# A change to a kernel

A Trainium2 kernel in Tile. Each change is traced through the code before it is run; then its result is given, and at the end why.

## The inputs

From the reference program:

~~~python
kernel_name = 'mk_conv_attn_hybrid_d2_conv_nchw256_b1f00c'
~~~

The reference program's inputs, by name, type and shape:

~~~text
x: float32 [4, 256, 64, 64]
L0_conv_w_in: float32 [256, 256]
L0_conv_w_out: float32 [256, 256]
L0_conv_w_gate: float32 [256, 256]
L0_conv_b_gate: float32 [256]
L0_conv_ln_g: float32 [256]
L0_conv_ln_b: float32 [256]
L0_conv_m_in_w: float32 [1024, 256]
L0_conv_m_conv_w: float32 [512, 4]
L0_conv_m_conv_b: float32 [512]
L0_conv_m_xproj_w: float32 [48, 512]
L0_conv_m_dt_w: float32 [512, 16]
L0_conv_m_dt_b: float32 [512]
L0_conv_m_Alog: float32 [512, 16]
L0_conv_m_D: float32 [512]
L0_conv_m_out_w: float32 [256, 512]
L1_attn_W_in: float32 [1160, 256]
L1_attn_conv_w: float32 [640, 4]
L1_attn_conv_b: float32 [640]
L1_attn_dt_bias: float32 [8]
L1_attn_A_log: float32 [8]
L1_attn_Dp: float32 [8]
L1_attn_gnorm_w: float32 [512]
L1_attn_norm_w: float32 [256]
L1_attn_W_out: float32 [256, 512]
L1_ffn_gate_w: float32 [256, 8]
L1_ffn_gate_b: float32 [8]
L1_ffn_w1: float32 [8, 256, 1024]
L1_ffn_b1: float32 [8, 1024]
L1_ffn_w2: float32 [8, 1024, 256]
L1_ffn_b2: float32 [8, 256]
~~~

## The kernel

This version passes the check below. Parts that the changes do not touch are left out, as marked.

~~~python
from bisect import insort
from contextlib import ExitStack
from heapq import heappop, heappush
import numpy as np
import concourse.bass as bass
import concourse.tile as tile
from concourse import mybir
from concourse.masks import make_identity
from concourse._compat import with_exitstack
F32 = mybir.dt.float32
U32 = mybir.dt.uint32
AF = mybir.ActivationFunctionType
ALU = mybir.AluOpType
AX = mybir.AxisListType
PSUM = bass.MemoryType.PSUM
DRAM = bass.MemoryType.DRAM
P = 128
T = 256
Q = 128
NS = T // Q
C = 256
DI = 512
KC = C // P
KD = DI // P
NST = 16
SQ = 4
R = P // SQ
NG = DI // R
DTR = 16
NH = 8
HD = 64
N2 = 64
TAPS = 4
DTK = 32
NE = 8
FF = 1024
KF = FF // P
FRONT0 = -25
# ... lines 39 to 45 stand in the diff
    @property
    def shape(self):
        return self.like.shape
    def _then(self, step, like, box=None):
        return Part(self.root, self.steps + (step,), like, box or self.box)
    def __getitem__(self, key):
# ... lines 52 to 64 left out
    def to_broadcast(self, shape):
        return self._then(lambda t: t.to_broadcast(shape), np.broadcast_to(self.like, shape))
    def partition_broadcast(self, n):
        return self._then(lambda t: t.partition_broadcast(n), np.broadcast_to(self.like[None], (n, *self.like.shape)))
    def rearrange(self, how, **sizes):
        return self._then(lambda t: t.rearrange(how, **sizes), self.like)
# ... lines 71 to 95 left out
        self.seq, self.engine, self.slot, self.step = seq, engine, slot, step
        self.calls, self.weight, self.lag = [], 0.0, 0.0
# ... lines 98 to 103 left out
class Plan:
# ... lines 105 to 112 left out
    def tile(self, make, shape, ring, depth, psum=False):
        return Part(Root(ring, depth, make, psum), (), np.broadcast_to(np.float32(0), shape), None)
    def fixed(self, ap):
# ... lines 116 to 118 left out
    def slot(self, n, step=0):
        self.now, self.step = n + step, step
    def note(self, engine, weight, f, args, kw, outs, ins, join=None, lag=0.0, port=False, ride=False):
        op = self.ops[-1] if join is not None and self.open == (join, self.now) else None
        if op is None:
            op = Op(len(self.ops), engine, self.now, self.step)
            self.ops.append(op)
        self.open = (join, self.now) if join is not None else None
        op.calls.append((f, args, kw))
        op.weight += weight
        op.lag = max(op.lag, lag)
        op.port, op.ride = op.port or port, op.ride or ride
        for parts, writes in ((ins, False), (outs, True)):
            for p in parts:
                if not isinstance(p, Part):
                    continue
                root = p.root
                if root not in op.roots:
                    op.roots.append(root)
                    root.left += 1
                    root.first = root.first or op
                for other, wrote, box in root.seen:
                    if other is not op and (writes or wrote) and p.meets(box):
                        op.deps.add(other)
                if writes and p.box is None:
                    root.seen.clear()
                root.seen.append((op, writes, p.box))
        return op
    @staticmethod
    def width(p):
        n = 1
        for d in p.shape[1:]:
            n *= d
        return n
    @staticmethod
    def on_sbuf(p):
# ... lines 155 to 164 stand in the diff
        self.note("ACT", w, self.nc.scalar.activation, (out, src, func), kw, (out,), (src, *kw.values()))
    def copy(self, out, src):
        self.note("ACT", 0.2 + self.width(out) / 1200, self.nc.scalar.copy, (out, src), {}, (out,), (src,))
    def acts(self, weight, calls):
        key = object()
        for f, args, out, src in calls:
            self.note("ACT", weight, f, args, {}, (out,) if out is not None else (), (src,), join=key)
    def dve(self, name, *args, **kw):
        out, *rest = (*args, *kw.values())
        tensors = [a for a in rest if isinstance(a, Part) or hasattr(a, "ap")]
        n = max(self.width(a) for a in (out, *tensors))
        port = len([a for a in tensors if self.on_sbuf(a) and self.width(a) > 1]) > 1
        if name == "tensor_tensor_scan":
            n, port = 2 * n, False
        op = self.note("DVE", 0.14 + n / 960, getattr(self.nc.vector, name), args, kw, (out,), rest, port=port)
        op.scan = name == "tensor_tensor_scan"
# ... lines 181 to 190 stand in the diff
        def f(out, rows, src):
            return self.nc.gpsimd.indirect_dma_start(
                out=out,
                out_offset=bass.IndirectOffsetOnAxis(ap=rows, axis=0),
                in_=src,
                in_offset=None,
# ... lines 197 to 203 stand in the diff
            op.missing = len(op.deps)
            for d in op.deps:
                d.users.append(op)
            op.ready = 0.0
        waiting = {e: [] for e in engines}
        could = {e: [] for e in engines}
        free = dict.fromkeys(engines, 0.0)
        port = {"DVE": 0.0, "POOL": 0.0}
        rings, queues, events = {}, {}, [0.0]
        for op in sorted(self.ops, key=lambda o: (o.slot, o.seq), reverse=True):
# ... lines 214 to 216 left out
        for op in self.ops:
            if not op.missing:
                heappush(waiting[op.engine], (0.0, op.seq, op))
# ... lines 220 to 231 left out
        while done < len(self.ops):
# ... lines 233 to 238 left out
            for e in engines:
# ... lines 240 to 263 left out
                if e == "DVE":
                    scan = op if op.scan else None
                    before, last = last, op
# ... lines 267 to 275 left out
                for u in op.users:
# ... lines 277 to 281 left out
                    if not u.missing:
                        heappush(waiting[u.engine], (u.ready, u.seq, u))
# ... lines 284 to 298 left out
def tile_conv_attn_hybrid(ctx: ExitStack, tc: tile.TileContext, a: dict, out: bass.AP, cap: int, st: int):
    nc = tc.nc
    mm = nc.tensor.matmul
    act = nc.scalar.activation
    tt = nc.vector.tensor_tensor
    ts = nc.vector.tensor_scalar
    x = a["x"]
    NB, _, L = x.shape
    NCH = L // T
    NT = NB * L
    NSLOT = NE * cap
    names = iter(range(10**9))
    def nm(s):
        return f"{s}_{next(names)}"
    const = ctx.enter_context(tc.tile_pool(name="const", bufs=1))
    dram1 = ctx.enter_context(tc.tile_pool(name="dram1", bufs=1, space=DRAM))
    tok_d = dram1.tile([NT, C], F32, name="tok_d")
    buf_d = dram1.tile([NSLOT + st, ROW], F32, name="buf_d")
    ident = const.tile([P, P], F32, name="ident")
# ... lines 318 to 324 left out
    one_c = column(1.0)
    eps5_c = column(1e-5)
    EPS = 1.1920928955078125e-07
    epsb_c = column(EPS * 1e-5)
    def mixers(es):
        wp = es.enter_context(tc.tile_pool(name="weights", bufs=1))
        dram2 = es.enter_context(tc.tile_pool(name="dram2", bufs=3, space=DRAM))
        wk = es.enter_context(tc.tile_pool(name="work", bufs=1))
        pw = es.enter_context(tc.tile_pool(name="pw", bufs=1, space=PSUM))
        pu = es.enter_context(tc.tile_pool(name="pu", bufs=1, space=PSUM))
        py_p = es.enter_context(tc.tile_pool(name="py", bufs=1, space=PSUM))
        def load(name, eng=nc.sync):
            src = a[name]
            t = wp.tile(list(src.shape), F32, name=f"w_{name}", tag=f"w_{name}")
            eng.dma_start(t, src)
            return t
        def bank_a():
            return pw.tile([P, 512], F32, name=nm("bank_a"), tag="a", bufs=2)
        w_in = load("w_in")
        w_gate = load("w_gate")
        b_gate = load("b_gate")
        ln_g = load("ln_g")
        ln_b = load("ln_b")
        m_in = load("m_in_w")
        m_cw = load("m_conv_w")
        m_cb = load("m_conv_b")
        m_xp = load("m_xproj_w")
        m_dtw = load("m_dt_w")
        dt_one = load("dt_one")
        neg_a0 = load("m_Alog")
        m_d = load("m_D")
        m_out = load("m_out_w")
# ... lines 357 to 363 stand in the diff
        s_cbbc = load("conv_b_bc", nc.scalar)
        s_dtb = load("dt_bias", nc.scalar)
        neg_a1 = load("A_log", nc.scalar)
# ... lines 367 to 381 stand in the diff
            return t
        mean_c = filled(1.0 / C, [P, P], "mean_c")
        ones = filled(1.0, [P, P], "ones")
        def mask(name, base, cm, step):
            t = wp.tile([P, P], F32, name=name, tag=name)
            nc.gpsimd.affine_select(
                out=t, in_=ones, pattern=[[step, P]], compare_op=ALU.is_ge, fill=0.0, base=base, channel_multiplier=cm
# ... lines 389 to 395 stand in the diff
            t = wp.tile([rows, n, rows], F32, name=name, tag=name)
# ... lines 397 to 403 stand in the diff
        tt(sum4, ident[:, :R], ident[:, R : 2 * R], ALU.add)
        for i in range(2, SQ):
            tt(sum4, sum4, ident[:, i * R : (i + 1) * R], ALU.add)
        def taps(scales, name):
            t = wp.tile([P, NG, R], F32, name=name, tag=name)
            for g in range(NG):
                nc.gpsimd.tensor_scalar(t[:, g], sum4, scales[:, g : g + 1], None, ALU.mult)
# ... lines 411 to 413 left out
        pt_s = bank_a()
        w_nat = wk.tile([P, KC, C], F32, name="w_nat", tag="sq", bufs=1)
# ... lines 416 to 421 left out
        pt_s = bank_a()
# ... lines 423 to 431 left out
        nc.scalar.copy(w_gate, pt_s.rearrange("p (k g) -> p k g", k=KC))
        w_cen = wp.tile([P, KC, C], F32, name="w_cen", tag="w_cen")
        w_mean = wp.tile([P, KC], F32, name="w_mean", tag="w_mean")
        for k in range(KC):
            nc.vector.tensor_reduce(w_mean[:, k : k + 1], w_in[:, k], AX.X, ALU.add)
        ts(w_mean, w_mean, -1.0 / C, None, ALU.mult)
        for k in range(KC):
            ts(w_cen[:, k], w_in[:, k], w_mean[:, k : k + 1], None, ALU.add)
        w_res = w_in
# ... lines 441 to 446 stand in the diff
            for k in range(KC):
                mm(pt_s[:, o : o + 1], m_in[:, k, o * P : (o + 1) * P], ln_b[:, k : k + 1], start=k == 0, stop=k == KC - 1)
        nc.scalar.copy(m_inb, pt_s[:, : 2 * KD])
        for k in range(KC):
            ts(m_in[:, k], m_in[:, k], ln_g[:, k : k + 1], None, ALU.mult)
        g_cen = g_w
        pt_s = bank_a()
        for k in range(KC):
# ... lines 455 to 460 stand in the diff
        nc.gpsimd.iota(
            base_slot, pattern=[[cap, NE]], base=0, channel_multiplier=0, allow_small_or_imprecise_dtypes=True
        )
        n_slots = wp.tile([P, NS], F32, name="n_slots", tag="n_slots")
# ... lines 465 to 471 stand in the diff
        )
        SETS = "natural_log_exp_and_others"
        nc.scalar.preload_act_table_set(SETS)
        r = Plan(tc)
        def work(shape, tag, bufs=1):
            return r.tile(lambda: wk.tile(shape, F32, name=nm(tag), tag=tag, bufs=bufs), shape, tag, bufs)
        def bank(pool, tag, bufs):
            def get(*shape):
                make = lambda: pool.tile([P, *shape], F32, name=nm(tag), tag=tag, bufs=bufs)
                return r.tile(make, [P, *shape], tag, bufs, psum=True)
            return get
        bank_a, bank_b, bank_c = bank(pw, "a", 2), bank(pw, "b", 1), bank(pw, "c", 2)
        bank_u = bank(pu, "ub", 1)
        bank_y = bank(py_p, "py", 1)
        def scratch(shape, tag):
            return r.tile(lambda: dram2.tile(shape, F32, name=nm(tag), tag=tag), shape, tag, 3)
        dests = r.fixed(dest_all)
        routed = r.fixed(buf_d)
        def load_x(k_, tag):
# ... lines 491 to 498 stand in the diff
            r.act(dst, src, AF.Ln, bias=eps, scale=scale)
            r.act(dst, dst, AF.Exp, scale=-0.5)
        def over_channels(t):
            return t[:, None, :].to_broadcast([P, KC, T])
        def halo(raw, tag, first):
            if first:
                r.gps("memset", raw[:, :, : TAPS - 1], 0.0)
            else:
                r.gps("tensor_copy", raw[:, :, : TAPS - 1], carry[tag])
        def keep(raw, tag):
            tail = work([raw.shape[0], raw.shape[1], TAPS - 1], f"tail_{tag}", 2)
            r.gps("tensor_copy", tail, raw[:, :, T:])
# ... lines 511 to 517 left out
        def tapped(d, j):
            t = work([P, SQ, T], "raw4", 3)
            for k in range(TAPS):
                r.dma(
                    "SP",
                    t[k * R : (k + 1) * R],
                    d[j * SQ : (j + 1) * SQ, :, k : k + T].rearrange("g c l -> c g l"),
                )
            return t
        def convolve(raw4, weights, j, dst, bias, get):
            pi = get(T)
            for i in range(SQ):
                r.mm(pi[i * R : (i + 1) * R], weights[:, j * SQ + i], raw4[:, i], start=True, stop=True)
            r.act(dst, pi, AF.Identity, bias=bias[:, j : j + 1])
# ... lines 532 to 540 stand in the diff
            xin = load_x(k_, "xin")
            k_.at(FRONT0 + 1)
            pc = bank_a(KC, T)
            for m in range(KC):
                for k in range(KC):
                    r.mm(pc[:, m], w_cen[:, k, m * P : (m + 1) * P], xin[:, k], start=k == 0, stop=k == KC - 1)
            sq = work([P, KC, T], "sq", 1)
            r.act(sq, pc, AF.Square)
            k_.pre0 = pre0 = work([P, KC + 2 * KD, T], "pre0")
            pg = bank_a(KC, T)
# ... lines 551 to 556 left out
            pv = bank_a(T)
            for k in range(KC):
                r.mm(pv, mean_c, sq[:, k], start=k == 0, stop=k == KC - 1)
            rstd = work([P, T], "rstd", 2)
# ... lines 561 to 565 left out
            for half in range(2):
                k_.at(FRONT0 + 3 + half)
                for mp in range(2):
# ... lines 569 to 574 left out
                    for m in range(2):
                        j = mp * 2 + m
                        o = half * KD + j
                        dst = raw[:, j, TAPS - 1 :] if half == 0 else pre0[:, KC + j]
                        r.act(dst, pi[:, m], AF.Identity, bias=m_inb[:, o : o + 1])
# ... lines 580 to 582 left out
            for j in range(KD):
                k_.at(FRONT0 + 5 + j)
                part = tapped(d, j)
                k_.at(FRONT0 + 7 + j)
                convolve(part, taps_m, j, pre0[:, KC + KD + j], m_cb, bank_a)
        def mid0(k_):
            pre0 = k_.pre0
# ... lines 590 to 610 stand in the diff
            dt = work([P, KD, T], "mid", 3)
            for mp in range(2):
                pp = bank_a(2, T)
                for m in range(2):
                    j = mp * 2 + m
                    r.mm(pp[:, m], m_dtw[:, j * P : (j + 1) * P], dbl[: DTR + 1], start=True, stop=True)
                r.act(e[:, mp * 2 : mp * 2 + 2], pp, AF.Abs)
                r.act(dt[:, mp * 2 : mp * 2 + 2], pp, AF.Relu)
            k_.at(MID0 + 3)
            r.act(e, e, AF.Exp, scale=-1.0)
            r.act(w, e, AF.Identity, bias=one_c)
# ... lines 622 to 642 left out
        def scan(k_):
# ... lines 644 to 646 left out
            for f in range(SQ):
                k_.at(f - AHEAD)
                t = work([P, 2, T], "bc4", SQ + 1)
                for q in range(SQ):
                    for s in range(2):
                        r.dma("SP", t[q * R : (q + 1) * R, s], k_.bc_d[s, f * SQ + q, :].partition_broadcast(R))
                bc4.append(t)
            for j in range(KD):
                both = []
                for name, src in (("dt4", k_.dt_d), ("u4", k_.u_d)):
                    k_.at(j * SQ - AHEAD)
                    t = work([P, SQ, T], name, 2)
                    for q in range(SQ):
                        r.dma(
                            "SP", t[q * R : (q + 1) * R], src[j * SQ : (j + 1) * SQ].rearrange("g c l -> c g l")
# ... lines 662 to 672 stand in the diff
                    r.gps("tensor_tensor", e0, e0, k_.prev.hlast[:, sl], ALU.mult)
                for f in range(SQ):
                    u = j * SQ + f
                    bc = bc4[f]
                    k_.at(u - 1)
                    da = decay_tile()
                    for q in range(SQ):
                        r.act(da[:, q, 1:], dt4[:, q, 1:], AF.Exp, scale=neg_a0[:, j * SQ + q, f : f + 1])
                    k_.at(u)
                    ub = bank_u(SQ, T)
                    r.tt(ub, u4, bc[:, 0, None, :].to_broadcast([P, SQ, T]), ALU.mult)
                    if later:
                        r.tt(ub[:, :, 0], ub[:, :, 0], e0[:, :, f], ALU.add)
                    h = work([P, SQ, T], "h", 3)
                    r.dve("tensor_tensor_scan", h.flat(), da.flat(), ub.flat(), 0.0, ALU.mult, ALU.add)
                    k_.at(u + 1)
                    r.copy(k_.hlast[:, sl, f], h[:, :, T - 1])
                    p = work([P, SQ, T], "p", 2)
                    r.gps("tensor_tensor", p, h, bc[:, 1, None, :].to_broadcast([P, SQ, T]), ALU.mult, ride=True)
                    k_.at(u + 2)
# ... lines 693 to 712 stand in the diff
            z = work([P, KC, T], "z")
            r.dma("SP", z, k_.z_d.rearrange("k p l -> p k l"))
            k_.at(TAIL)
            po = bank_b(KC, T)
# ... lines 717 to 758 stand in the diff
            halo(rbc, "rbc", first)
            k_.at(TAIL + 4)
            for mp in range(2):
                pi = bank_b(2, T)
                for m in range(2):
                    o = DI + (mp * 2 + m) * P
                    for k in range(KC):
                        r.mm(pi[:, m], s_in[:, k, o : o + P], xn[:, k], start=k == 0, stop=k == KC - 1)
                r.copy(raw[:, mp * 2 : mp * 2 + 2, TAPS - 1 :], pi)
            keep(raw, "raw1")
            d = to_taps(raw, "raw1_d")
            k_.at(TAIL + 5)
            pi = bank_b(T)
            o = 2 * DI
            for k in range(KC):
                r.mm(pi, s_in[:, k, o : o + P], xn[:, k], start=k == 0, stop=k == KC - 1)
# ... lines 775 to 788 stand in the diff
                pi = bank_b(2, T)
                for m in range(2):
                    o = (mp * 2 + m) * P
                    for k in range(KC):
                        r.mm(pi[:, m], s_in[:, k, o : o + P], xn[:, k], start=k == 0, stop=k == KC - 1)
                r.copy(pre1[:, mp * 2 : mp * 2 + 2], pi)
            k_.at(TAIL + 6)
            e = work([P, NS, NH], "de", 2)
            w = work([P, NS, NH], "dw", 2)
            r.act(e, v, AF.Abs)
            r.act(e, e, AF.Exp, scale=-1.0)
            r.act(w, e, AF.Identity, bias=one_c)
# ... lines 801 to 820 left out
        def ssd(k_):
            sz = k_.pre1[:, :KD]
# ... lines 823 to 839 left out
            for s in range(NS):
# ... lines 841 to 876 left out
                po = bank_c(KD, Q)
# ... lines 878 to 887 left out
                r.tt(sz[:, :, sl], sz[:, :, sl], po, ALU.mult)
                ph = bank_c(hh, HD)
# ... lines 890 to 892 left out
                r.tt(new, state, hend[:, :, None].to_broadcast([P, hh, HD]), ALU.mult)
                r.tt(new, new, ph, ALU.add)
                carry["state"] = new
            k_.at(SSD + 7)
            k_.sq = work([P, KD, T], "cum")
            r.act(k_.sq, sz, AF.Square)
        def back1(k_):
# ... lines 900 to 941 stand in the diff
                return t[:, :, None].to_broadcast([P, NS, NE])
            def along(t):
                return t[:, None].to_broadcast([P, NS, NE])
            ex = small("ex")
            r.tt(ex, pl, rstd.to_broadcast([P, NS, NE]), ALU.mult)
            r.tt(ex, ex, along(g_b), ALU.add)
            red = work([P, 5, NS], "red", 2)
            top, den, best, pos, slot = (red[:, i] for i in range(5))
            r.dve("tensor_reduce", top, ex, AX.X, ALU.max)
            r.tt(ex, ex, per(top), ALU.subtract)
            hot = work([P, NS, NE], "hot", 2)
            r.dve("scalar_tensor_tensor", hot, ex, 0.0, along(rank), ALU.is_equal, ALU.mult)
            r.act(ex, ex, AF.Exp)
            k_.at(BACK + 3)
# ... lines 956 to 962 stand in the diff
                r.gps("memset", seen[:, 0], 0.0)
            else:
                r.gps("tensor_tensor", seen[:, 0], carry["seen"][:, NS - 1], carry["hot"][:, NS - 1], ALU.add)
            for s in range(1, NS):
# ... lines 967 to 985 stand in the diff
        n_clear = 16
        for i in range(n_clear):
            r.slot(2 * i)
            k = NSLOT // n_clear // P
            dst = buf_d[i * P * k : (i + 1) * P * k, :].rearrange("(p k) w -> p k w", p=P)
            r.dma("SP", dst, blank[:, None].to_broadcast([P, k, ROW]), lag=12.0, also=routed)
        dst = buf_d[NSLOT:].rearrange("(p k) w -> p k w", p=P)
        r.dma("SP", dst, blank[:, None].to_broadcast([P, st // P, ROW]), lag=12.0, also=routed)
        lag = 2
        for i in range(len(chunks) + lag):
            one = chunks[i] if i < len(chunks) else None
            two = chunks[i - lag] if i >= lag else None
            if one:
                front0(one)
            todo = []
            if one:
                one.at(MID0)
                todo.append(one.pre0)
            if two:
                two.at(SSD - 1)
# ... lines 1006 to 1012 stand in the diff
            if one:
                for stage in (mid0, scan, tail0, front1):
                    stage(one)
            if two:
                ssd(two)
                back1(two)
        seen = work([P, NS, NE], "seen", 2)
        r.gps("tensor_tensor", seen[:, 0], carry["seen"][:, NS - 1], carry["hot"][:, NS - 1], ALU.add)
        total = bank_c(NE)
        r.mm(total, ones, seen[:, 0], start=True, stop=True)
        r.copy(r.fixed(counts), total)
        r.issue()
    def experts(es):
        wp = es.enter_context(tc.tile_pool(name="expert_w", bufs=3))
        wk = es.enter_context(tc.tile_pool(name="expert_work", bufs=2))
        pt_p = es.enter_context(tc.tile_pool(name="pt", bufs=2, space=PSUM))
        ph_p = es.enter_context(tc.tile_pool(name="ph", bufs=4, space=PSUM))
        po_p = es.enter_context(tc.tile_pool(name="po", bufs=2, space=PSUM))
# ... lines 1031 to 1034 left out
        def line(shape, name, dt=F32):
            return cp.tile([P, *shape], dt, name=name, tag=name)
        def iota(shape, name, pattern, cm=0):
# ... lines 1038 to 1042 left out
        one = line([NE], "one")
# ... lines 1044 to 1079 left out
        W1, W2 = KC * FF, KF * C
        for i in range(nblk):
            w = wp.tile([P, W1 + W2 + KF + C], F32, name=nm("w"), tag="w")
            gather(w, a["w_exp"], w_at[:, i : i + 1], NE * P)
            w1 = w[:, :W1].rearrange("p (k f) -> p k f", k=KC)
            w2 = w[:, W1 : W1 + W2].rearrange("p (k d) -> p k d", k=KF)
            b1 = w[:, W1 + W2 : W1 + W2 + KF]
            b2 = w[:, W1 + W2 + KF :]
            rows = wk.tile([P, nj, ROW], F32, name=nm("rows"), tag="rows", bufs=4)
            for j in range(nj):
# ... lines 1090 to 1098 stand in the diff
                for j in range(nj):
                    nc.tensor.transpose(pt[:, k, j * P : (j + 1) * P], tn[:, j, k * P : (k + 1) * P], ident)
            nc.vector.tensor_copy(xt, pt)
            hid = wk.tile([P, KF, st], F32, name=nm("hid"), tag="hid")
            for f in range(KF):
                ph = ph_p.tile([P, st], F32, name=nm("ph"), tag="ph")
                for k in range(KC):
                    mm(ph, w1[:, k, f * P : (f + 1) * P], xt[:, k], start=k == 0, stop=k == KC - 1)
                if f % 4 != 3:
                    act(hid[:, f], ph, AF.Relu, bias=b1[:, f : f + 1])
                else:
                    ts(hid[:, f], ph, b1[:, f : f + 1], 0.0, ALU.add, ALU.max)
            y = wk.tile([P, nj, C], F32, name=nm("y"), tag="y")
            fixed = wk.tile([P, nj, C], F32, name=nm("fixed"), tag="fixed")
            ok = wk.tile([P, nj, C], U32, name=nm("ok"), tag="ok", bufs=1)
            po = po_p.tile([P, nj, C], F32, name=nm("po"), tag="po")
            for j in range(nj):
                for f in range(KF):
# ... lines 1117 to 1129 stand in the diff
                    out_offset=bass.IndirectOffsetOnAxis(ap=number[:, j : j + 1], axis=0),
                    in_=fixed[:, j],
                    in_offset=None,
                    bounds_check=NT - 1,
                    oob_is_err=False,
                )
    def turn(es):
        wk = es.enter_context(tc.tile_pool(name="out_work", bufs=6))
        pt_p = es.enter_context(tc.tile_pool(name="out_ps", bufs=6, space=PSUM))
        W = 512
        nj = W // P
        for b in range(NB):
            for c in range(L // W):
                i = b * L + c * W
                rows = wk.tile([P, nj, C], F32, name=nm("outrows"), tag="outrows")
                nc.sync.dma_start(rows, tok_d[i : i + W].rearrange("(j p) d -> p j d", p=P))
                o = wk.tile([P, KC, W], F32, name=nm("o"), tag="o")
                for k in range(KC):
                    pt = pt_p.tile([P, W], F32, name=nm("pto"), tag="pto")
# ... lines 1149 to 1174 left out
    at = {k[8:]: np.asarray(v) for k, v in i.items() if k.startswith("L1_attn_")}
# ... lines 1176 to 1218 left out
def kernel(**inputs):
# ... lines 1220 to 1224 left out
    cap = max(1, math.ceil(1.25 * nb * hh * ww / NE))
    nc = bacc.Bacc("TRN2", target_bir_lowering=False, num_devices=1)
    arrays, args = {}, {}
    for name, v in given.items():
        arrays[f"in_{name}_dram"] = v
        args[name] = nc.dram_tensor(
# ... lines 1231 to 1237 left out
~~~

## The check

Each version is built for the chip and then run in the instruction-level simulator with its race detector on. The run must end, and the outputs must be finite and agree with the reference within bounds. A version can fail by a data race, a semaphore race, a deadlock, NaN or inf, wrong values, a read of memory that it has not written, or a refusal by the build. The simulator fills memory that was never written with NaN and refuses most reads of bytes that still belong to an earlier tile. Tile gives a tile its slot at its first write; tiles of one tag take their slots in the order in which the code first writes them, while other ready work may be reordered; a deadlock over slots is found when the kernel is built. The race detector takes semaphore waits and drains, with what follows from them, as order. Queue order serves between TensorE's matmuls and transposes, except in the row-tile case below; on another engine it does not order a compute instruction's write after an earlier compute instruction's read, whatever the distance. It also counts as data races, when nothing orders them, two engines on one PSUM bank and 32-partition quadrant, reads included; two matmuls from different row tiles of one tiling mode into one bank and quadrant; and two Pool instructions in which different Q7 cores both read or both write the same 16 partitions, the cores being counted from each operand's start partition. A wait on an engine's compute instruction covers its earlier compute instructions. Most reads of SBUF or PSUM bytes last written under another tensor's name are refused, padding included.

## Change 1, to the kernel above

~~~diff
--- before.py
+++ after.py
@@ -39,7 +39,9 @@
 MID0 = -16
 TAIL, SSD, BACK = 18, 29, 37
 AHEAD = 4
-ROW = C + 4
+SHIFT = {}
+TOK = 4
+ROW = TOK + C
 class Part:
     def __init__(self, root, steps, like, box):
         self.root, self.steps, self.like, self.box = root, steps, like, box
@@ -155,10 +157,10 @@
         return not (isinstance(p, Part) and p.root.psum) and not isinstance(p, (int, float)) and p is not None
     def mm(self, out, left, right, **kw):
         rows, n = out.shape[0], self.width(right)
-        w = max(0.3, n / 600) if rows > 64 else max(0.2, n / 1000) if rows > 32 else max(0.2, n / 1100)
+        w = max(0.24, n / 550) if rows > 64 else max(0.16, n / 900) if rows > 32 else max(0.15, n / 1500)
         self.note("PE", w, self.nc.tensor.matmul, (out, left, right), kw, (out,), (left, right), join=out.root)
     def transpose(self, out, src, ident):
-        w = 0.06 + 0.1 * src.shape[0] / P
+        w = 0.08 + 0.1 * src.shape[0] / P
         self.note("PE", w, self.nc.tensor.transpose, (out, src, ident), {}, (out,), (src,), join=out.root)
     def act(self, out, src, func, **kw):
         w = 0.2 + self.width(out) / 1200
@@ -181,10 +183,10 @@
     def tt(self, out, a, b, op):
         self.dve("tensor_tensor", out, a, b, op)
     def gps(self, name, *args, ride=False):
-        w = 0.17 + self.width(args[0]) * 2.1e-3
+        w = 0.3 + self.width(args[0]) * 2.02e-3
         f = getattr(self.nc.gpsimd, name)
         self.note("POOL", w, f, args, {}, (args[0],), args[1:], port=True, ride=ride)
-    def dma(self, engine, out, src, lag=4.5, also=None):
+    def dma(self, engine, out, src, lag=5.5, also=None):
         f = (self.nc.scalar if engine == "ACT" else self.nc.sync).dma_start
         self.note(engine, 0.47, f, (out, src), {}, (out, also), (src,), lag=lag)
     def scatter(self, out, rows, src, bound):
@@ -197,7 +199,7 @@
                 bounds_check=bound,
                 oob_is_err=False,
             )
-        self.note("POOL", 1.0, f, (out, rows, src), {}, (out,), (rows, src), lag=4.0)
+        self.note("POOL", 1.8, f, (out, rows, src), {}, (out,), (rows, src), lag=4.0)
     def order(self):
         engines = ("PE", "DVE", "ACT", "POOL", "SP")
         for op in self.ops:
@@ -357,7 +359,8 @@
         w_out = load("w_out")
         act(neg_a0, neg_a0, AF.Exp)
         ts(neg_a0, neg_a0, -1.0, None, ALU.mult)
-        s_in = load("W_in", nc.scalar)
+        s_in = wp.tile([P, KC, 2 * DI + 2 * N2 + NH + NE], F32, name="w_W_in", tag="w_W_in")
+        nc.scalar.dma_start(s_in[:, :, :-NE], a["W_in"])
         s_cw = load("conv_w", nc.scalar)
         s_cb = load("conv_b", nc.scalar)
         s_cwbc = load("conv_w_bc", nc.scalar)
@@ -367,15 +370,16 @@
         s_d = load("Dp", nc.scalar)
         s_gn = load("gnorm_w", nc.scalar)
         s_nw = load("norm_w", nc.scalar)
-        s_out = load("W_out", nc.scalar)
+        s_out = wp.tile([P, KD, C + NE], F32, name="w_W_out", tag="w_W_out")
+        nc.scalar.dma_start(s_out[:, :, :C], a["W_out"])
         g_w = load("gate_w", nc.scalar)
         g_b = load("gate_b", nc.scalar)
         act(neg_a1, neg_a1, AF.Exp)
         ts(neg_a1, neg_a1, -1.0, None, ALU.mult)
         for k in range(KC):
-            ts(s_in[:, k], s_in[:, k], s_nw[:, k : k + 1], None, ALU.mult)
+            ts(s_in[:, k, :-NE], s_in[:, k, :-NE], s_nw[:, k : k + 1], None, ALU.mult)
         for k in range(KD):
-            ts(s_out[:, k], s_out[:, k], s_gn[:, k : k + 1], None, ALU.mult)
+            ts(s_out[:, k, :C], s_out[:, k, :C], s_gn[:, k : k + 1], None, ALU.mult)
         def filled(value, shape, name):
             t = wp.tile(shape, F32, name=name, tag=name)
             nc.gpsimd.memset(t, value)
@@ -389,7 +393,6 @@
             )
             return t
         upto = mask("upto", 0, -1, 1)
-        before = mask("before", -1, -1, 1)
         after = mask("after", -1, 1, -1)
         def diagonal(scales, name):
             rows, n = scales.shape
@@ -397,7 +400,6 @@
             for i in range(n):
                 nc.gpsimd.tensor_scalar(t[:, i], ident[:rows, :rows], scales[:, i : i + 1], None, ALU.mult)
             return t
-        diag_d0 = diagonal(m_d, "diag_d0")
         diag_d1 = diagonal(s_d, "diag_d1")
         diag_bc = diagonal(s_cwbc, "diag_bc")
         sum4 = wp.tile([P, R], F32, name="sum4", tag="sum4")
@@ -441,6 +443,7 @@
         for k in range(KC):
             blk = w_res[:, k, k * P : (k + 1) * P]
             tt(blk, blk, ident, ALU.add)
+        ts(w_out, w_out, 0.5, None, ALU.mult)
         m_inb = wp.tile([P, 2 * KD], F32, name="m_inb", tag="m_inb")
         pt_s = bank_a()
         for o in range(2 * KD):
@@ -455,6 +458,19 @@
             mm(pt_s[:, :NE], mean_c, g_w[:, k], start=k == 0, stop=k == KC - 1)
         for k in range(KC):
             tt(g_cen[:, k], g_w[:, k], pt_s[:, :NE], ALU.subtract)
+        nc.scalar.copy(s_in[:, :, -NE:], g_cen)
+        for k in range(KD):
+            pt_s = bank_a()
+            for m in range(KC):
+                nc.tensor.transpose(pt_s[:, m * P : (m + 1) * P], s_out[:, k, m * P : (m + 1) * P], ident)
+            turned = wk.tile([P, KC, P], F32, name=nm("turned"), tag="sq", bufs=1)
+            nc.scalar.copy(turned, pt_s[:, :C].rearrange("p (m l) -> p m l", m=KC))
+            pt_s = bank_a()
+            for m in range(KC):
+                mm(pt_s[:, :NE], turned[:, m], g_cen[:, m], start=m == 0, stop=m == KC - 1)
+            nc.scalar.copy(s_out[:, k, C:], pt_s[:, :NE])
+        py = py_p.tile([P, 512], F32, name="py0", tag="py", bufs=1)
+        mm(py, ident, s_in[:, 0, :512], start=True, stop=True)
         rank = wp.tile([P, NE], F32, name="rank", tag="rank")
         nc.gpsimd.iota(rank, pattern=[[-1, NE]], base=NE, channel_multiplier=0, allow_small_or_imprecise_dtypes=True)
         base_slot = wp.tile([P, NE], F32, name="base_slot", tag="base_slot")
@@ -465,7 +481,7 @@
         nc.gpsimd.memset(n_slots, float(NSLOT))
         blank = wp.tile([P, ROW], F32, name="blank", tag="blank")
         nc.gpsimd.memset(blank, 0.0)
-        nc.gpsimd.memset(blank[:, C + 3 :], float(NT))
+        nc.gpsimd.memset(blank[:, 3:TOK], float(NT))
         number = wp.tile([P, NS], F32, name="number", tag="number")
         nc.gpsimd.iota(
             number, pattern=[[P, NS]], base=0, channel_multiplier=1, allow_small_or_imprecise_dtypes=True
@@ -491,8 +507,11 @@
             xin = work([P, KC, T], tag)
             r.dma("SP", xin, x[k_.b].rearrange("(k p) l -> p k l", p=P)[:, :, k_.c * T : (k_.c + 1) * T])
             return xin
-        def silus(*tiles):
+        def half_tanh(t):
+            return nc.scalar.activation(t, t, AF.Tanh, scale=0.5)
+        def silus(*tiles, gates=0):
             calls = [(nc.scalar.activation, (t, t, AF.Silu), t, t) for t in tiles]
+            calls += [(half_tanh, (t[:, :KC],), t[:, :KC], t[:, :KC]) for t in tiles[:gates]]
             calls.append((nc.scalar.preload_act_table_set, (SETS,), None, None))
             r.acts(sum(0.2 + Plan.width(t) / 1200 for t in tiles) / len(calls) + 2.6 / len(calls), calls)
         def inv_sqrt(dst, src, eps, scale=1.0):
@@ -532,9 +551,10 @@
         carry = {}
         class Chunk:
             def __init__(self, i, b, c):
-                self.i, self.b, self.c = i, b, c
+                self.i, self.b, self.c, self.nth = i, b, c, -1
             def at(self, n):
-                r.slot(self.i * NST, n)
+                self.nth += 1
+                r.slot(self.i * NST, n + SHIFT.get(self.nth, 0.0))
         def front0(k_):
             first = k_.c == 0
             k_.at(FRONT0)
@@ -590,21 +610,17 @@
             xs = pre0[:, KC + KD :]
             k_.gx_d = scratch([2 * KD, P, T], "gx_d")
             r.dma("ACT", k_.gx_d.rearrange("k p l -> p k l"), pre0[:, KC:])
+            k_.z_d = scratch([KC, P, T], "z_d")
+            r.dma("ACT", k_.z_d.rearrange("k p l -> p k l"), pre0[:, :KC])
             k_.at(MID0 + 1)
             rows = DTK + 2 * NST
             pd = bank_a(T)
             for k in range(KD):
                 r.mm(pd[:rows], m_xp[:, k], xs[:, k], start=k == 0, stop=k == KD - 1)
-            z = pre0[:, :KC]
-            r.act(z, z, AF.Exp, scale=-1.0)
             dbl = work([rows, T], "dbl")
             r.act(dbl, pd[:rows], AF.Identity, bias=dt_one)
             k_.bc_d = scratch([2, NST, T], "bc_d")
             r.dma("ACT", k_.bc_d.rearrange("s n l -> (s n) l"), dbl[DTK:rows])
-            r.act(z, z, AF.Ln, bias=one_c)
-            r.act(z, z, AF.Exp, scale=-1.0)
-            k_.z_d = scratch([KC, P, T], "z_d")
-            r.dma("ACT", k_.z_d.rearrange("k p l -> p k l"), z)
             k_.at(MID0 + 2)
             e = work([P, KD, T], "mid", 3)
             w = work([P, KD, T], "mid", 3)
@@ -662,11 +678,13 @@
                         )
                     both.append(t)
                 dt4, u4 = both
-                gx = work([P, 2, T], "gx", 2)
-                r.dma("SP", gx, k_.gx_d.rearrange("(s j) p l -> j p s l", s=2)[j])
+                if j % 2 == 0:
+                    gx = work([P, 2, 2, T], "gx", 2)
+                    for s in range(2):
+                        r.dma("SP", gx[:, s], k_.gx_d[s * KD + j : s * KD + j + 2].rearrange("j p l -> p j l"))
                 sl = slice(j * SQ, (j + 1) * SQ)
+                k_.at(j * SQ - 1)
                 if later:
-                    k_.at(j * SQ - 1)
                     e0 = work([P, SQ, SQ], "e0", 2)
                     r.gps("tensor_tensor", e0, neg_a0[:, sl], dt4[:, :, 0:1].to_broadcast([P, SQ, SQ]), ALU.mult)
                     r.act(e0, e0, AF.Exp)
@@ -693,20 +711,22 @@
                     if f == 0:
                         if j % 2 == 0:
                             py = bank_y(2, T)
-                        r.mm(py[:, j % 2], diag_d0[:, j], gx[:, 1], start=True, stop=False, skip_group_check=True)
+                            for i in range(2):
+                                r.act(py[:, i], gx[:, 1, i], AF.Copy, scale=m_d[:, j + i : j + i + 1])
                     for i in range(SQ):
                         r.mm(
                             py[i * R : (i + 1) * R, j % 2],
                             sum4,
                             p[:, i],
                             start=False,
-                            stop=f == SQ - 1 and i == SQ - 1,
+                            stop=j % 2 == 1 and f == SQ - 1 and i == SQ - 1,
                             skip_group_check=True,
                         )
                     r.open = None
                 if j == 0:
                     k_.g = work([P, KD, T], "g0")
-                r.tt(k_.g[:, j], gx[:, 0], py[:, j % 2], ALU.mult)
+                if j % 2 == 1:
+                    r.tt(k_.g[:, j - 1 : j + 1], gx[:, 0], py, ALU.mult)
         def tail0(k_):
             k_.at(TAIL - AHEAD)
             xin = load_x(k_, "xtail")
@@ -717,42 +737,56 @@
             for m in range(KC):
                 for k in range(KD):
                     r.mm(po[:, m], m_out[:, k, m * P : (m + 1) * P], k_.g[:, k], start=k == 0, stop=k == KD - 1)
-            r.tt(z, z, po, ALU.mult)
+            r.dve("scalar_tensor_tensor", z, z, 1.0, po, ALU.add, ALU.mult)
             k_.at(TAIL + 1)
-            po = bank_b(KC, T)
-            for m in range(KC):
+            k_.x1 = x1 = bank_b(NS, C)
+            for s in range(NS):
+                toks = slice(s * Q, (s + 1) * Q)
                 for k in range(KC):
-                    r.mm(po[:, m], w_res[:, k, m * P : (m + 1) * P], xin[:, k], start=k == 0, stop=False)
+                    r.mm(x1[:, s], xin[:, k, toks], w_res[:, k], start=k == 0, stop=False)
                 for k in range(KC):
-                    r.mm(po[:, m], w_out[:, k, m * P : (m + 1) * P], z[:, k], start=False, stop=k == KC - 1)
-            k_.x1 = x1 = z
-            r.copy(x1, po)
+                    r.mm(x1[:, s], z[:, k, toks], w_out[:, k], start=False, stop=k == KC - 1)
         def front1(k_):
             first = k_.c == 0
             x1 = k_.x1
+            stats = work([P, NS, nc.vector.BN_STATS_DIM], "stats", 2)
+            mv = work([P, NS, nc.vector.BN_AGGR_DIM], "mv", 2)
+            for s in range(NS):
+                r.dve("bn_stats", out=stats[:, s], in_=x1[:, s])
+                r.dve("bn_aggr", out=mv[:, s], in_=stats[:, s])
             k_.at(TAIL + 2)
-            pm = bank_b(T)
+            logs = work([P, 2, NS], "logs", 2)
+            scale = work([P, 2, NS], "scale", 2)
+            shift = work([P, 2, NS], "shift", 2)
+            ratio = work([P, NS], "ratio", 2)
+            r.act(logs[:, 0], mv[:, :, 1], AF.Ln, bias=epsb_c, scale=1.0 + EPS)
+            r.act(logs[:, 1], mv[:, :, 1], AF.Ln, bias=eps5_c)
+            r.act(scale, logs, AF.Exp, scale=-0.5)
+            r.dve(
+                "scalar_tensor_tensor",
+                shift,
+                mv[:, None, :, 0].to_broadcast([P, 2, NS]),
+                -1.0,
+                scale,
+                ALU.mult,
+                ALU.mult,
+            )
+            r.act(ratio, logs[:, 0], AF.Exp, scale=0.5)
+            xn1 = work([P, NS, C], "xn1")
+            for s in range(NS):
+                r.act(xn1[:, s], x1[:, s], AF.Identity, scale=scale[:, 0, s : s + 1], bias=shift[:, 0, s : s + 1])
+            r.act(scale[:, 1], scale[:, 1], AF.Identity, bias=one_c)
+            k_.res = res = work([P, NS, C + NE], "res1", 2)
+            for s in range(NS):
+                r.act(res[:, s, :C], x1[:, s], AF.Identity, scale=scale[:, 1, s : s + 1], bias=shift[:, 1, s : s + 1])
+            k_.at(TAIL + 3)
+            pt = bank_b(KC, T)
             for k in range(KC):
-                r.mm(pm, mean_c, x1[:, k], start=k == 0, stop=k == KC - 1)
-            xc = work([P, KC, T], "xc1")
-            r.tt(xc, x1, pm[:, None, :].to_broadcast([P, KC, T]), ALU.subtract)
-            sq = work([P, KC, T], "sq", 1)
-            r.act(sq, xc, AF.Square)
-            k_.at(TAIL + 3)
-            pv = bank_b(T)
-            for k in range(KC):
-                r.mm(pv, mean_c, sq[:, k], start=k == 0, stop=k == KC - 1)
-            rboth = work([P, T], "rstd", 2)
-            rstd = work([P, T], "rstd", 2)
-            r.act(rboth, pv, AF.Ln, bias=epsb_c, scale=1.0 + EPS)
-            r.act(rstd, pv, AF.Ln, bias=eps5_c)
-            r.act(rboth, rboth, AF.Exp, scale=-0.5)
-            r.act(rstd, rstd, AF.Exp, scale=-0.5)
+                for s in range(NS):
+                    r.transpose(pt[:, k, s * Q : (s + 1) * Q], xn1[:, s, k * P : (k + 1) * P], ident)
             xn = work([P, KC, T], "t")
-            r.tt(xn, xc, over_channels(rboth), ALU.mult)
-            k_.res = res = work([P, KC, T], "res1", 2)
-            r.tt(res, xc, over_channels(rstd), ALU.mult)
-            r.tt(res, res, x1, ALU.add)
+            r.copy(xn, pt)
+            r.tt(ratio, ratio, scale[:, 1], ALU.mult)
             raw = work([P, KD, TAPS - 1 + T], "raw")
             rbc = work([P, 1, TAPS - 1 + T], "rbc")
             halo(raw, "raw1", first)
@@ -775,14 +809,15 @@
             r.copy(rbc[:, 0, TAPS - 1 :], pi)
             keep(rbc, "rbc")
             o = 2 * DI + 2 * N2
-            pd = bank_b(NS, NH)
+            pd = bank_b(NS, NH + NE)
             for s in range(NS):
                 for k in range(KC):
                     r.mm(
-                        pd[:, s], xn[:, k, s * Q : (s + 1) * Q], s_in[:, k, o : o + NH], start=k == 0, stop=k == KC - 1
+                        pd[:, s], xn[:, k, s * Q : (s + 1) * Q], s_in[:, k, o:], start=k == 0, stop=k == KC - 1
                     )
             v = work([P, NS, NH], "dv", 2)
-            r.tt(v, pd, s_dtb[:, None].to_broadcast([P, NS, NH]), ALU.add)
+            r.tt(v, pd[:, :, :NH], s_dtb[:, None].to_broadcast([P, NS, NH]), ALU.add)
+            r.tt(res[:, :, C:], pd[:, :, NH:], ratio[:, :, None].to_broadcast([P, NS, NE]), ALU.mult)
             k_.pre1 = pre1 = work([P, 2 * KD, T], "pre1")
             for mp in range(2):
                 k_.at(TAIL + 6 + mp)
@@ -900,42 +935,34 @@
             b, c = k_.b, k_.c
             sz = k_.pre1[:, :KD]
             k_.at(BACK)
-            pm = bank_c(T)
-            for k in range(KD):
-                r.mm(pm, mean_c, k_.sq[:, k], start=k == 0, stop=k == KD - 1)
-            rr = work([P, T], "rstd", 2)
+            pm = bank_c(NS)
+            for s in range(NS):
+                for k in range(KD):
+                    r.mm(
+                        pm[:, s : s + 1], k_.sq[:, k, s * Q : (s + 1) * Q], mean_c[:, :1], start=k == 0, stop=k == KD - 1
+                    )
+            rr = work([P, NS], "rr", 2)
             inv_sqrt(rr, pm, eps5_c, scale=C / DI)
-            po = bank_c(KC, T)
-            for m in range(KC):
+            i0 = (b * L + c * T) // P
+            row = work([P, NS, ROW + NE], "row")
+            for s in range(NS):
+                po = bank_c(C + NE)
                 for k in range(KD):
-                    r.mm(po[:, m], s_out[:, k, m * P : (m + 1) * P], sz[:, k], start=k == 0, stop=k == KD - 1)
-            t2 = work([P, KC, T], "t2")
-            r.tt(t2, po, over_channels(rr), ALU.mult)
-            r.tt(t2, t2, k_.res, ALU.add)
+                    r.mm(po, sz[:, k, s * Q : (s + 1) * Q], s_out[:, k], start=k == 0, stop=k == KD - 1)
+                r.dve("scalar_tensor_tensor", row[:, s, TOK:], po, rr[:, s : s + 1], k_.res[:, s], ALU.mult, ALU.add)
             k_.at(BACK + 1)
-            pr = bank_c(NS, C)
-            for s in range(NS):
-                for k in range(KC):
-                    r.transpose(pr[:, s, k * P : (k + 1) * P], t2[:, k, s * Q : (s + 1) * Q], ident)
-            pl = bank_c(NS, NE)
-            for s in range(NS):
-                for k in range(KC):
-                    r.mm(pl[:, s], t2[:, k, s * Q : (s + 1) * Q], g_cen[:, k], start=k == 0, stop=k == KC - 1)
-            i0 = (b * L + c * T) // P
-            row = work([P, NS, ROW], "row")
-            for s in range(NS):
-                r.copy(row[:, s, :C], pr[:, s])
-            r.dma("SP", tok_d[i0 * P : i0 * P + T].rearrange("(s p) d -> p s d", p=P), row[:, :, :C])
-            r.gps("tensor_scalar", row[:, :, C + 3], number, float(i0 * P), None, ALU.add)
+            pl = row[:, :, ROW:]
+            r.dma("SP", tok_d[i0 * P : i0 * P + T].rearrange("(s p) d -> p s d", p=P), row[:, :, TOK:ROW])
+            r.gps("tensor_scalar", row[:, :, 3], number, float(i0 * P), None, ALU.add)
             stats = work([P, NS, nc.vector.BN_STATS_DIM], "stats", 2)
             mv = work([P, NS, nc.vector.BN_AGGR_DIM], "mv", 2)
             for s in range(NS):
-                r.dve("bn_stats", out=stats[:, s], in_=pr[:, s])
+                r.dve("bn_stats", out=stats[:, s], in_=row[:, s, TOK:ROW])
                 r.dve("bn_aggr", out=mv[:, s], in_=stats[:, s])
-            rstd = row[:, :, C + 1 : C + 2]
+            rstd = row[:, :, 1:2]
             inv_sqrt(rstd, mv[:, :, 1:2], eps5_c)
             k_.at(BACK + 2)
-            r.dve("scalar_tensor_tensor", row[:, :, C + 2 : C + 3], mv[:, :, 0:1], -1.0, rstd, ALU.mult, ALU.mult)
+            r.dve("scalar_tensor_tensor", row[:, :, 2:3], mv[:, :, 0:1], -1.0, rstd, ALU.mult, ALU.mult)
             def small(tag):
                 return work([P, NS, NE], tag, 2)
             def per(t):
@@ -956,7 +983,7 @@
             r.dve("tensor_reduce", best, hot, AX.X, ALU.max)
             r.tt(hot, hot, per(best), ALU.is_equal)
             r.dve("tensor_reduce", den, ex, AX.X, ALU.add)
-            r.dve("reciprocal", row[:, :, C], den)
+            r.dve("reciprocal", row[:, :, 0], den)
             k_.at(BACK + 4)
             seen = small("seen")
             if k_.i == 0:
@@ -967,19 +994,19 @@
                 r.gps("tensor_tensor", seen[:, s], seen[:, s - 1], hot[:, s - 1], ALU.add)
             carry["seen"], carry["hot"] = seen, hot
             pp = bank_c(NS, NE)
-            r.mm(pp, before, hot, start=True, stop=False)
+            r.mm(pp, upto, hot, start=True, stop=False)
             r.mm(pp, ones, seen, start=False, stop=True)
             k_.at(BACK + 5)
             r.tt(ex, hot, pp, ALU.mult)
             r.dve("tensor_reduce", pos, ex, AX.X, ALU.add)
             r.tt(ex, hot, along(base_slot), ALU.mult)
             r.dve("tensor_reduce", slot, ex, AX.X, ALU.add)
-            r.dve("scalar_tensor_tensor", slot, slot, float(-NSLOT), pos, ALU.add, ALU.add)
-            r.dve("scalar_tensor_tensor", slot, pos, float(cap), slot, ALU.is_lt, ALU.mult)
+            r.dve("scalar_tensor_tensor", slot, slot, float(-NSLOT - 1), pos, ALU.add, ALU.add)
+            r.dve("scalar_tensor_tensor", slot, pos, float(cap), slot, ALU.is_le, ALU.mult)
             r.tt(dests[:, i0 : i0 + NS], slot, n_slots, ALU.add)
             k_.at(BACK + 6)
             for s in range(NS):
-                r.scatter(routed, dests[:, i0 + s : i0 + s + 1], row[:, s], NSLOT - 1)
+                r.scatter(routed, dests[:, i0 + s : i0 + s + 1], row[:, s, :ROW], NSLOT - 1)
         chunks = [Chunk(b * NCH + c, b, c) for b in range(NB) for c in range(NCH)]
         for k_, prev in zip(chunks[1:], chunks):
             k_.prev = prev
@@ -1006,7 +1033,7 @@
                 todo += [two.pre1, two.bcs]
             if one:
                 one.at(MID0)
-                silus(one.pre0)
+                silus(one.pre0, gates=1)
             if two:
                 two.at(SSD - 1)
                 silus(two.pre1, two.bcs)
@@ -1090,9 +1117,9 @@
                 gather(rows[:, j], buf_d, row_at[:, i, j : j + 1], NSLOT + st)
             tn = wk.tile([P, nj, C], F32, name=nm("tn"), tag="tn")
             for j in range(nj):
-                act(tn[:, j], rows[:, j, :C], AF.Identity, scale=rows[:, j, C + 1 : C + 2], bias=rows[:, j, C + 2 : C + 3])
+                act(tn[:, j], rows[:, j, TOK:], AF.Identity, scale=rows[:, j, 1:2], bias=rows[:, j, 2:3])
             number = wk.tile([P, nj], U32, name=nm("number"), tag="number", bufs=4)
-            nc.vector.tensor_copy(number, rows[:, :, C + 3])
+            nc.vector.tensor_copy(number, rows[:, :, 3])
             xt = wk.tile([P, KC, st], F32, name=nm("xt"), tag="xt")
             pt = pt_p.tile([P, KC, st], F32, name=nm("pt"), tag="pt")
             for k in range(KC):
@@ -1117,13 +1144,13 @@
                     mm(po[:, j], hid[:, f, j * P : (j + 1) * P], w2[:, f], start=f == 0, stop=f == KF - 1)
             tt(y, po, b2[:, None].to_broadcast([P, nj, C]), ALU.add)
             for j in range(nj):
-                act(y[:, j], y[:, j], AF.Copy, scale=rows[:, j, C : C + 1])
+                act(y[:, j], y[:, j], AF.Copy, scale=rows[:, j, 0:1])
             ts(fixed, y, -1e4, 1e4, ALU.max, ALU.min)
             ts(ok, y, 0.0, 0.0, ALU.mult, ALU.is_equal)
             nc.vector.copy_predicated(fixed, ok, y)
             tt(ok, y, y, ALU.not_equal)
             nc.vector.copy_predicated(fixed, ok, zero[:, None].to_broadcast([P, nj, C]))
-            tt(fixed, fixed, rows[:, :, :C], ALU.add)
+            tt(fixed, fixed, rows[:, :, TOK:], ALU.add)
             for j in range(nj):
                 nc.gpsimd.indirect_dma_start(
                     out=tok_d,
~~~

### Trace

1. The diff in order:
- Constants: `ROW = TOK + C` is still 260. The metadata moves to columns 0..3 and the token to 4..259. `SHIFT` is empty.
- Plan weights and lags change.
- `s_in` becomes [P, 2, 1168] and `s_out` [P, 4, 264]. The mask `before` and the diagonal `diag_d0` go, and `w_out` is halved.
- `g_cen` is appended to `s_in`. The product of `s_out` and `g_cen` is appended to `s_out`. `py0` is written once.
- `silus` gains a tanh, and `z_d` is stored earlier.
- `gx` is loaded per pair, `py` is seeded by ACT, and `g` is formed per pair.
- `x1` is token-major in bank_b. The norm uses `bn_stats`, and xn is transposed back.
- `pd` gains NE columns and `res` becomes [P, 2, 264].
- `back1` is token-major, `row` is [P, 2, 268], `upto` replaces `before`, and the experts read the new columns.

2. Does every byte of `s_in` have a writer? The DMA fills `[:, :, :-NE]`, 1160 columns: 1024 + 128 + 8, the shape that the old slices imply. The scale by `s_nw` covers the same columns. `nc.scalar.copy(s_in[:, :, -NE:], g_cen)` fills 1160..1167 before the Plan runs. The read `s_in[:, k, o:]` with o = 1152 takes 16 columns, which equals NH + NE.

3. `s_out`, k = 0: two transposes fill `pt_s` columns 0..127 and 128..255. `turned` is [P, 2, 128] with channel c on the partitions. The matmul of `turned[:, m]` with `g_cen[:, m]` gives out[di, e], and the copy puts it in columns 256..263. For k = 3 the steps are the same. `turned` uses tag "sq" with one buffer, and each trip's tile is last read by its two matmuls, so the next write waits only on earlier work. The first 256 columns are scaled by `s_gn` beforehand, so the product carries that scale.

4. Is the gate algebra kept? Old: sigmoid(z) by Exp, Ln, Exp on the silu'd tile. New: Silu over all of `pre0`, then `half_tanh` on `t[:, :KC]`, giving tanh(z/2). The tail forms (tanh + 1) * po, and `w_out` carries 0.5. Since sigmoid(z) = (1 + tanh(z/2))/2, the values agree. Only `silus(one.pre0, gates=1)` takes the tanh; `pre1` does not. The store to `z_d` follows the tanh through the dependence on `pre0`.

5. `gx`: `gx_d` holds gates at 0..3 and xs at 4..7. j = 0 loads 0:2 and 4:6; j = 2 loads 2:4 and 6:8. `gx[:, 1, i]` is xs of j+i, scaled by `m_d[:, j+i]`, which is what the old diagonal matmul gave. For j = 1 and j = 3 the tile is reused, and `gx[:, 0]`, `py` and `g[:, j-1:j+1]` are all [P, 2, 256].

6. The ACT seed of `py` is the suspicious part: do matmuls with `start=False` add to it? The Trainium skill's PSUM page says that ACT writes leave the written-bits alone, and that a matmul without first_mm adds only where the bit is set. Setup runs `mm(py, ident, s_in[:, 0, :512], start=True, stop=True)`, which sets all 512 columns in all four quadrants. Pool `py_p` has one tag with one buffer, and 2 * 256 floats fill that bank, so each `bank_y` tile is the same physical bank. No later matmul into a `bank_y` tile has `start=True`; the old `start=True` line is gone. Clearing acts only on the addressed bank, so banks a, b, c and ub cannot disturb it. The bits therefore stay set for every chunk, and the 32 matmuls per half add to the seed.

7. Could the seed collide with PE or DVE on that bank? Both seeds precede the matmuls in code. For j = 2 the new tile waits for the release after `r.tt(k_.g...)` at j = 1. If the Plan moves the seed of half 1 beside matmuls on half 0, Tile still orders the two engines on the bank, and the result does not change. The reduced `stop` has no effect on the bits.

8. `x1`: for s = 0 the group is two `w_res` and two `w_out` matmuls into columns 0..255. s = 1 starts only afterwards, so its clear hits a finished group. bank_b has one buffer, so does `pt = bank_b(KC, T)` deadlock with it? x1's readers are `bn_stats`, the xn1 activations and the res activations. None needs `pt`, so the release comes first. res (i) waits on `back1` of chunk i-2, at slot 16i+5 against 16i+20, and that work uses bank_c, not bank_b.

9. Norm: shift = -mean * scale for both rows, computed before `scale[:, 1]` gains 1. Then res = x1(1 + r) - mean * r, which equals xc * r + x1. `ratio` = exp(0.5 ln) = 1/scale0, later multiplied by (1 + r). Columns of `g_cen` sum to zero over channels, so g·res = (1 + r) g·xc, exactly pd times ratio. The transposes give `pt[:, k, s*128..]` from `xn1[:, s, k*128..]`, restoring channel-major xn.

10. `back1`: `pm[:, s:s+1]` is a sum over 512 channels divided by 256, and scale C/DI makes it the mean. `po` is 264 floats, 1056 bytes, within one bank. The DVE instruction has one PSUM tensor, one SBUF tensor and a [P,1] scalar. It writes row columns 4..267, and `pl` is 260..267. Columns 0 (reciprocal), 1 (rstd), 2 (shift) and 3 (number) are written before `row[:, s, :ROW]` is scattered.

11. Does `upto` shift the slots? It keeps j >= p, so the count includes the token itself: pos is one larger. `-NSLOT - 1` removes it, and `is_le` cap equals the old `is_lt`. At pos 1 the slot offset is 0; at pos = cap it is cap-1; at cap+1 the destination is NSLOT and is dropped. `blank[:, 3:TOK]` is column 3, matching `rows[:, :, 3]` in the experts.

12. Space: gx +4096, xn1 +2048, weights +192, res +128, row +64, small tiles about +320. Removed: diag_d0 2048, before 512, xc1 2048, t2 2048. The net is near +200 bytes; the total cannot be formed from the printed lines.

13. `stats` and `mv` now serve two stages with two buffers each. Each holder releases after local ACT and DVE work, with no circular need. PSUM banks: a 2, b 1, c 2, ub 2, py 1, that is eight.

14. Forecast: no fault was found. The riskiest new access is the accumulation onto the ACT seed in `py`, closed by the full-bank setup matmul into `py0`. What remains is rounding in the routing logits, the left-out lines, and unseen space.

Verdict before the run: it passes the check (chance of passing: 83 in 100).

### Result

The version passed the check.

## Why change 1 passed

A near version read memory that it had not written, or went out of bounds:

~~~text
RuntimeError: Attempt to read data for sbuf tensor w_W_in_126 (id: 27) accessed memory that's partially uninitialized
~~~

From that version to this one:

~~~diff
--- before.py
+++ after.py
@@ -187,5 +187,5 @@
         f = getattr(self.nc.gpsimd, name)
         self.note("POOL", w, f, args, {}, (args[0],), args[1:], port=True, ride=ride)
-    def dma(self, engine, out, src, lag=6.5, also=None):
+    def dma(self, engine, out, src, lag=5.5, also=None):
         f = (self.nc.scalar if engine == "ACT" else self.nc.sync).dma_start
         self.note(engine, 0.47, f, (out, src), {}, (out, also), (src,), lag=lag)
@@ -378,5 +378,5 @@
         ts(neg_a1, neg_a1, -1.0, None, ALU.mult)
         for k in range(KC):
-            ts(s_in[:, k], s_in[:, k], s_nw[:, k : k + 1], None, ALU.mult)
+            ts(s_in[:, k, :-NE], s_in[:, k, :-NE], s_nw[:, k : k + 1], None, ALU.mult)
         for k in range(KD):
             ts(s_out[:, k, :C], s_out[:, k, :C], s_gn[:, k : k + 1], None, ALU.mult)
@@ -1009,5 +1009,4 @@
                 r.scatter(routed, dests[:, i0 + s : i0 + s + 1], row[:, s, :ROW], NSLOT - 1)
         chunks = [Chunk(b * NCH + c, b, c) for b in range(NB) for c in range(NCH)]
-        chunks = chunks[:20]
         for k_, prev in zip(chunks[1:], chunks):
             k_.prev = prev
~~~

`s_in` is now allocated 1168 columns wide, but `nc.scalar.dma_start(s_in[:, :, :-NE], a["W_in"])` fills only columns 0..1159. The last 8 get their first bytes later, from `nc.scalar.copy(s_in[:, :, -NE:], g_cen)`. Any full-width read between the two meets unwritten memory. The in-place scale sits exactly there, and `ts(s_in[:, k, :-NE], s_in[:, k, :-NE], ...)` keeps it to the loaded 1160 columns.

The near version had `ts(s_in[:, k], s_in[:, k], ...)`. Its message names `w_W_in` and says "partially uninitialized", which fits 8 unwritten columns out of 1168 in each k. Its other differing lines, the DMA `lag` estimate and `chunks[:20]`, decide neither the width of that read nor what was written before it. The rule is the checker's: such a read of bytes never written, by an in-place scale like this one, is refused. In the passing version the later matmul over `s_in[:, k, o:]`, 16 columns from 1152, finds all of them written.

The ACT seed of `py` is a separate risk. The Trainium skill's PSUM page says that such a write leaves the written-bits alone. The full-bank `mm(py, ident, s_in[:, 0, :512], start=True, stop=True)` sets them, and no printed later matmul into `py` clears them.

The trace in hindsight. The forecast was right. Step 2 decided the point that the near version's run exposes: it matched the 1160 loaded columns with the scaled ones and placed the `g_cen` copy before the read of 16 columns.

Step 6 is false in "the 32 matmuls per half": one half, `py[:, j % 2]`, gets 4 trips of f times 4 of i, so 16; 32 is both halves together. The bit argument stands.

The numbers of step 12 recount: 6848 bytes added, 6656 removed, net +192. The eight banks of step 13 hold too. Step 14 left rounding in the routing logits, unseen space and left-out lines open; the pass settles them for the checker. Behaviour on a chip was not run.

To carry over. When a change widens a weight tile past what its load fills and appends columns later, check that every setup operation in between, in-place scaling above all, is sliced to the loaded columns.
